# AdaLN transformer block: windowed attention, then a sign-weight GELU feed-forward

A Trainium2 kernel in raw Bass, and a series of changes to it. Each change is traced through the code, then its result is given.

`phase_a` runs attention over 8 batch blocks of 8 items each, and `phase_b` runs the feed-forward layer over 16 units of 512 tokens, reading the `x1` that `phase_a` stores. Each engine has its own instruction stream: sync moves data, the tensor engine multiplies into PSUM banks, scalar applies activations, vector does reductions and scalings, and GPSIMD does the remaining elementwise work. `batches` and `over_units` give every engine the same loop: a first step written out, a rolled `Fori` over pairs, and a written-out tail that drains the pipeline. Many buffers have two slots chosen by parity. Order between engines comes from semaphores, whose awaited counts inside the loops are computed from the block or unit number; on the vector engine `link` also waits for the instruction just issued.

## The inputs

The reference program's inputs, by name, type and shape:

~~~text
L0_attn_hidden_states: float32 [8, 1024, 256]
L0_attn_Wq: float32 [256, 256]
L0_attn_bq: float32 [256]
L0_attn_Wk: float32 [256, 256]
L0_attn_bk: float32 [256]
L0_attn_Wv: float32 [256, 256]
L0_attn_bv: float32 [256]
L0_attn_Wo: float32 [256, 256]
L0_attn_bo: float32 [256]
L0_ffn_w1: float32 [1024, 256]
L0_ffn_b1: float32 [1024]
L0_ffn_w2: float32 [256, 1024]
L0_ffn_b2: float32 [256]
L0_c: float32 [8, 256]
L0_wmod: float32 [256, 1536]
~~~

## The kernel

This version passes the check below. Parts that the changes do not touch are left out, as marked.

~~~python
from contextlib import ExitStack
import concourse.bass as bass
from concourse import mybir
ALU = mybir.AluOpType
ACT = mybir.ActivationFunctionType
AX = mybir.AxisListType.X
F32 = mybir.dt.float32
F32R = mybir.dt.float32r
P = 128
NB = 8
L = 1024
E = 256
EC = E // P
H = 16
D = E // H
WIN = 64
PAIRS = 4
HALF = L // 2
F = 1024
FC = F // P
ITEMS = 8
SCALE = float(D) ** -0.5
EPS = 1e-5
DVE_BEFORE, DVE_FIRST, DVE_STEPS = 16, 28, 29
F_BEFORE, F_STEPS = 4, 6
SA, CA, SB, CB = range(4)
MOD_BLOCKS = (0, 1, 3, 4)
TOK = 512
TT = TOK // P
def at_least(engine, sem, value):
    if isinstance(value, int) and value <= 0:
        return
    engine.wait_ge(sem, value)
def known_below(value, limit):
    return not isinstance(value, int) or value < limit
def known_from(value, limit):
    return not isinstance(value, int) or value >= limit
def batches(engine, iteration):
    iteration(0, 0)
    with engine.Fori(0, 2) as it:
        iteration(it * 2 + 1, 1)
        iteration(it * 2 + 2, 0)
    for b in range(5, NB + 1):
        iteration(b, b % 2)
def stage_count(b, k):
    return 12 * b + k
def small_count(name, b):
# ... lines 48 to 55 left out
    if isinstance(b, int) and b == NB - 1:
        return 8 * b - 1 + order + 1
    return 8 * b - 1 + order + 1
def adaln_block(nc, x, wq, bq, wk, bk, wv, bv, wo, bo, w1, w1t, b1, w2t, b2, ct, wmod, wkt, ident_in, hmask_in, out):
    x1 = nc.dram_tensor("x1_between", (NB, L, E), F32).ap()
    gates = nc.dram_tensor("gates_between", (NB, 2 * E), F32).ap()
    with ExitStack() as ctx:
        def sb(name, shape, dt=F32, stack=ctx):
            return stack.enter_context(nc.sbuf_tensor(name, shape, dt))
        def sem(name, stack=ctx):
            return stack.enter_context(nc.semaphore(name))
# ... lines 67 to 69 left out
        psum = [ctx.enter_context(nc.psum_tensor(f"bank{i}", [P, 512], F32)) for i in range(8)]
# ... lines 71 to 73 left out
def phase_a(nc, psum, ident, modt, neg_half, x, wq, bq, wk, bk, wv, bv, wo, bo, ct, wmod, wkt, ident_in, hmask_in,
            gates, x1):
    with ExitStack() as ctx:
        def sb(name, shape, dt=F32):
            return ctx.enter_context(nc.sbuf_tensor(name, shape, dt))
        def sem(name):
            return ctx.enter_context(nc.semaphore(name))
        WQ, WK, WV, WO = range(4)
# ... lines 82 to 103 left out
        h_hi = sb("h_hi", [P, EC, L], F32R)
        h_lo = sb("h_lo", [P, EC, L], F32R)
        k_full = sb("k_full", [P, HALF])
        k_parts = sb("k_parts", [P, 2, EC, HALF], F32R)
        k_diag = [sb(f"k_diag{c}", [P, 2, 2, 4, HALF], F32R) for c in range(EC)]
        q_full = sb("q_full", [P, HALF])
        q_stack = sb("q_stack", [P, 4, PAIRS, 3, WIN], F32R)
        v_diag = sb("v_diag", [P, 2, 2 * PAIRS, H // 2, 2 * D])
        prob = sb("prob", [P, 4, 512])
        row_max = sb("row_max", [P, 2, 8])
        row_sum = sb("row_sum", [P, 2, 8])
        row_inv = sb("row_inv", [P, 2, 8])
        prob_t = sb("prob_t", [P, 2, 512])
        ctx_full = sb("ctx_full", [P, HALF])
        ctx_hi = sb("ctx_hi", [P, EC, HALF], F32R)
        ctx_lo = sb("ctx_lo", [P, EC, HALF], F32R)
        attn_tmp = sb("attn_tmp", [P, 512])
        gate_now = sb("gate_now", [P, E])
        gated_bias = sb("gated_bias", [P, E])
        h_tok = sb("h_tok", [P, EC])
# ... lines 124 to 170 left out
        stage_full = sem("stage_full")
        stage_free = sem("stage_free")
        h_lo_ready = sem("h_lo_ready")
        k_lo_ready = sem("k_lo_ready")
        k_diag_loaded = [sem(f"k_diag_loaded{c}") for c in range(EC)]
        q_lo_ready = sem("q_lo_ready")
        score_full = sem("score_full")
        shifted = sem("shifted")
        exp_done = sem("exp_done")
        inv_ready = sem("inv_ready")
        prob_ready = sem("prob_ready")
        turned_full = sem("turned_full")
# ... lines 183 to 196 left out
        N_ROLLED = 6
# ... lines 198 to 205 left out
        def lagging(b, i, lag):
            n, j = (b, i - lag) if i >= lag else (b - 1, i - lag + ITEMS)
            return (n, j) if known_from(n, 0) and known_below(n, NB) else None
        block = ctx.enter_context(nc.Block())
        @block.sync
        def _(sp):
            def load_x(dst, loaded, b):
                for dram, tile in transfers(x[b], dst):
                    sp.dma_start(tile, dram).then_inc(loaded, 16)
            def load_gate(b):
                row = gates[b:b + 1, 0:E] if isinstance(b, int) else gates[bass.ds(b, 1), 0:E]
                sp.dma_start(gate_now[:], row.broadcast_to([P, E])).then_inc(gate_loaded, 16)
            def spread_keys(b, c):
                at_least(sp, score_full, ITEMS * b - ITEMS + 4 + 4 * c)
                at_least(sp, k_lo_ready, (b + 1) * 2 + c - 1)
                for head in range(8):
                    for dup in range(2):
                        to = 64 * dup + D * (head % 4)
                        sp.dma_start(k_diag[c][to:to + D, :, head // 4, head % 4, :].bitcast(F32),
                                     k_parts[D * head:D * head + D, :, c, :].bitcast(F32)).then_inc(k_diag_loaded[c], 16)
            load_x(x_ln, x_ln_loaded, 0)
            sp.dma_start(c_t[:], ct.rearrange("(c p) b -> p c b", p=P)).then_inc(mod_loaded, 16)
            sp.dma_start(wmod_sb, wmod.rearrange("(c p) n -> p c n", p=P)).then_inc(mod_loaded, 16)
            for dst, src in (
                (ident[:], ident_in),
                (w_k, wk.rearrange("(c p) n -> p c n", p=P)),
                (w_q[:], wq.rearrange("(c p) n -> p c n", p=P)),
                (w_v[:], wv.rearrange("(c p) n -> p c n", p=P)),
                (w_o, wo.rearrange("(c p) n -> p c n", p=P)),
                (w_kt[:], wkt.rearrange("(c p) n -> p c n", p=P)),
                (hmask[:], hmask_in),
                (bias_q[:], bq),
                (bias_k[:], bk),
                (bias_v[:], bv),
                (bias_o[:], bo.rearrange("(a n) -> a n", a=1).broadcast_to([P, E])),
            ):
                sp.dma_start(dst, src).then_inc(setup_loaded, 16)
            at_least(sp, gates_ready, 1)
            sp.dma_start(gates, gate_rows).then_inc(gates_stored, 16)
            at_least(sp, xn_ready, 2)
            load_x(x_ln, x_ln_loaded, 1)
            at_least(sp, zeroed, 2)
            spread_keys(0, 0)
            at_least(sp, weights_ready, 1)
            load_x(x_res, x_res_loaded, 0)
            at_least(sp, gates_stored, 16)
            load_gate(0)
            def iteration(b, par):
                if known_below(b, NB):
                    spread_keys(b, 1)
                if known_below(b, NB - 1):
                    spread_keys(b + 1, 0)
                if known_below(b, NB - 2):
                    at_least(sp, xn_ready, 2 * b + 4)
                    load_x(x_ln, x_ln_loaded, b + 2)
                if known_from(b, 1):
                    at_least(sp, res_added, 4 * b)
                    for dram, tile in transfers(x1[b - 1], x_res):
                        sp.dma_start(dram, tile).then_inc(x1_stored, 16)
                    if known_below(b, NB):
                        at_least(sp, x1_stored, 16 * N_ROLLED * b)
                        load_x(x_res, x_res_loaded, b)
                        load_gate(b)
            batches(sp, iteration)
            at_least(sp, x1_stored, 16 * N_ROLLED * NB)
# ... lines 271 to 280 left out
            def stage_bank(b, k):
                at_least(pe, stage_free, stage_count(b, k) - 2)
                return stage[k % 2]
            def small_bank(name, b):
                at_least(pe, small_free, small_count(name, b) - 1)
                return small
# ... lines 287 to 357 left out
            def global_out(b):
                bank = small_bank("out", b)
                exact(bank[:, 0:E], [(g_hi[:, c, :], g_lo[:, c, :]) for c in range(EC)],
                      [(w_hi[:, WO, c, :], w_lo[:, WO, c, :]) for c in range(EC)]).then_inc(small_full, 1)
# ... lines 362 to 433 left out
            def iteration(b, par):
                old = rest(b)
                new = stage_one(b + 1) if known_below(b, NB - 1) else [[]] * ITEMS
                for i in range(ITEMS):
                    if known_below(b, NB):
                        scores(b, i)
                    if (at := lagging(b, i, 2)) is not None:
                        turn_probs(*at)
                    if (at := lagging(b, i, 3)) is not None:
                        mix(*at, par if i >= 3 else 1 - par)
                    for step in old[i] + new[i]:
                        step()
# ... lines 446 to 466 left out
        def _(act):
            def filled(b, k):
                at_least(act, stage_full, stage_count(b, k))
                return stage[k % 2]
            def modulate(b, par, half, c, k):
# ... lines 472 to 477 left out
                nc.scalar.activation(h_hi[:, c, cols], bank[:], ACT.Identity, scale=scale,
                                     bias=shift).then_inc(stage_free, 1)
            def take_keys(b, c, k):
                bank = filled(b, k)
# ... lines 482 to 484 left out
                nc.scalar.activation(k_parts[:, 0, c, :], bank[:], ACT.Identity,
                                     bias=bias_k[:, c:c + 1]).then_inc(stage_free, 1)
            def take_queries(b, c, k):
                bank = filled(b, k)
# ... lines 489 to 491 left out
                for g in range(2):
                    rows = slice(64 * g, 64 * g + 64)
                    done = nc.scalar.activation(q_stack[rows, 2 * c + g, :, 0:3:2, :],
                                                bank[rows, :].rearrange("r (p a q) -> r p a q", a=2, q=WIN),
                                                ACT.Identity, bias=bias_q[rows, c:c + 1])
                done.then_inc(stage_free, 1)
            def take_values(b, par_b, two, k):
                bank = filled(b, k)
# ... lines 500 to 502 left out
                for par in range(2):
                    src = bank[64 * par:64 * par + 64, :].rearrange("k (p j h d) -> k p j h d", p=2, j=H // 2, h=2)
                    for h2 in range(2):
                        dst = v_diag[64 * h2:64 * h2 + 64, par_b, 4 * two + par:4 * two + par + 3:2, :,
                                     D * h2:D * h2 + D]
                        done = nc.scalar.copy(dst, src[:, :, :, h2, :])
                done.then_inc(stage_free, 1)
            def take_global_scores(b, half, k):
                bank = filled(b, k)
# ... lines 512 to 514 left out
                nc.scalar.activation(g_score[:, half * HALF:(half + 1) * HALF], bank[0:H, :], ACT.Identity,
                                     bias=key_bias[:, 0:1]).then_inc(stage_free, 1)
            def global_exp(b):
                at_least(act, g_shift_ready, b + 1)
                nc.scalar.activation(g_score[:], g_score[:], ACT.Exp, scale=SCALE,
                                     bias=g_shift[:, 0:1]).then_inc(g_exp_done, 1)
            def exponentials(b, i):
                at_least(act, shifted, ITEMS * b + i + 1)
                nc.scalar.activation(prob[:, i % 4, :], prob[:, i % 4, :], ACT.Exp, scale=SCALE).then_inc(exp_done, 1)
            def copy_turned(b, i):
                at_least(act, turned_full, ITEMS * b + i + 1)
                at_least(act, mix_done, ITEMS * b + i - 1)
                nc.scalar.copy(prob_t[:, i % 2, :], turned[i % 2][:]).then_inc(turned_copied, 1)
# ... lines 528 to 535 left out
            def stage_one(b, par):
                return [
                    [],
                    [],
# ... lines 540 to 547 left out
            def iteration(b, par):
                new = stage_one(b + 1, 1 - par) if known_below(b, NB - 1) else [[]] * ITEMS
                cur = known_below(b, NB)
                for i in range(ITEMS):
                    if cur:
                        if i == 0:
                            global_exp(b)
                        exponentials(b, i)
                    if (at := lagging(b, i, 2)) is not None:
                        copy_turned(*at)
                    if i == 0 and cur:
                        take_queries(b, 1, 12)
                    if i == 2 and known_from(b, 1):
                        take_context(b - 1, 1)
                    if i == 6 and cur:
                        take_context(b, 0)
                    for step in new[i]:
                        step()
# ... lines 566 to 573 left out
        def _(dve):
            steps = {"at": 0}
            def link(instruction):
                steps["at"] = steps["at"] + 1
                instruction.then_inc(dve_step, 1)
                at_least(dve, dve_step, steps["at"])
            def emptied(name, b):
                at_least(dve, small_full, small_count(name, b))
            def shift_scores(b, i):
                rows = score[i % 2][:].rearrange("q (h k) -> q h k", k=WIN)
                at_least(dve, score_full, ITEMS * b + i + 1)
                link(nc.vector.reduce_max(row_max[:, i % 2, :], rows, AX))
                at_least(dve, turned_full, ITEMS * b + i - 3)
                nc.vector.tensor_tensor(prob[:, i % 4, :].rearrange("q (h k) -> q h k", k=WIN), rows,
                                        row_max[:, i % 2, :].unsqueeze(2).broadcast_to([P, 8, WIN]),
                                        ALU.subtract).then_inc(shifted, 1)
            def invert_sums(b, i):
                at_least(dve, exp_done, ITEMS * b + i + 1)
                link(nc.vector.reduce_sum(row_sum[:, i % 2, :], prob[:, i % 4, :].rearrange("q (h k) -> q h k", k=WIN), AX))
                at_least(dve, prob_ready, ITEMS * b + i - 1)
                nc.vector.reciprocal(row_inv[:, i % 2, :], row_sum[:, i % 2, :]).then_inc(inv_ready, 1)
            def statistics(b, tiles, half=None):
                for t in tiles:
                    at_least(dve, x_ln_loaded, 16 * N_ROLLED * (b + 1))
                    done = nc.vector.bn_stats(stats[:, t, :], x_ln[:, t, :])
                if half is None:
                    return
                link(done)
                at_least(dve, rstd_ready, 2 * b + half)
                nc.vector.memset(var_eps[:, 4 * half:4 * half + 4], EPS)
                for t in range(4 * half, 4 * half + 4):
                    done = nc.vector.bn_aggr(mean_var[:, t, :], stats[:, t, :])
                link(done)
                part = var_eps[:, 4 * half:4 * half + 4]
                nc.vector.tensor_tensor(part, part, mean_var[:, 4 * half:4 * half + 4, 1],
                                        ALU.add).then_inc(stats_ready, 1)
# ... lines 610 to 617 left out
            def pick_modulation(b, par):
                at = b if not isinstance(b, int) else b
                src = modt[:, SA:CA + 1, :, at:at + 1] if isinstance(b, int) else modt[:, SA:CA + 1, :, bass.ds(b, 1)]
                nc.vector.tensor_copy(mod_now[:, par, :, :],
                                      src.rearrange("p j c b -> p j (c b)")).then_inc(mod_now_ready, 1)
            def low_queries(b, c):
                at_least(dve, stage_free, stage_count(b, 7 + 5 * c))
                for g in range(2):
                    rows, other = slice(64 * g, 64 * g + 64), slice(64 - 64 * g, 128 - 64 * g)
                    done = nc.vector.tensor_tensor(
                        q_stack[other, 2 * c + g, :, 0:3:2, :],
                        q_full[rows, :].rearrange("r (p a q) -> r p a q", a=2, q=WIN),
                        q_stack[rows, 2 * c + g, :, 0:3:2, :].bitcast(F32), ALU.subtract)
                done.then_inc(q_lo_ready, 1)
            def token_h(b):
                at_least(dve, stage_free, stage_count(b, 5))
                at_least(dve, h_lo_ready, 4 * b + 4)
                if known_from(b, 1):
                    emptied("query", b - 1)
                nc.vector.tensor_tensor(h_tok[:].unsqueeze(2), h_hi[:, :, L - 1:L].bitcast(F32),
                                        h_lo[:, :, L - 1:L].bitcast(F32), ALU.add).then_inc(h_tok_ready, 1)
            def take_query(b):
                emptied("query", b)
                link(nc.vector.tensor_tensor(q_tok[:], small[:, 0:EC], bias_q[:], ALU.add))
                nc.vector.tensor_tensor(q_heads[:], hmask[:], q_tok[:].unsqueeze(2).broadcast_to([P, EC, H]),
                                        ALU.mult).then_inc(small_free, 1)
            def take_direction(b):
                emptied("direction", b)
                nc.vector.tensor_copy(key_bias[:], small[0:H, 2 * H:2 * H + 1])
                both = small[:, 0:2 * H].rearrange("p (e h) -> p e h", e=EC)
                link(nc.vector.tensor_copy(key_hi[:], both))
                nc.vector.tensor_tensor(key_lo[:], both, key_hi[:].bitcast(F32), ALU.subtract).then_inc(small_free, 1)
            def global_shift(b):
                at_least(dve, stage_free, stage_count(b, 10))
                link(nc.vector.reduce_max(g_max[:], g_score[:], AX))
                nc.vector.tensor_scalar_mul(g_shift[:], g_max[:], -SCALE).then_inc(g_shift_ready, 1)
            def global_probs(b):
                at_least(dve, g_exp_done, b + 1)
                link(nc.vector.reduce_sum(g_sum[:], g_score[:], AX))
                link(nc.vector.reciprocal(g_inv[:], g_sum[:]))
                nc.vector.tensor_scalar_mul(g_score[:], g_score[:], g_inv[:, 0:1]).then_inc(g_prob_ready, 1)
            def take_turn(b):
                emptied("turn", b)
                nc.vector.tensor_copy(g_prob_t[:].rearrange("p t h -> p (t h)"),
                                      small[:, 0:8 * H]).then_inc(small_free, 1)
# ... lines 663 to 724 left out
            def iteration(b, par):
                if not isinstance(b, int) or 1 <= b < NB:
                    steps["at"] = DVE_BEFORE + DVE_FIRST + DVE_STEPS * (b - 1)
                for i in range(ITEMS):
                    if known_below(b, NB):
                        shift_scores(b, i)
                        if i == 0:
                            global_probs(b)
                    if (at := lagging(b, i, 1)) is not None:
                        invert_sums(*at)
                    slot_steps(b, par, i)
# ... lines 736 to 772 left out
        @block.gpsimd
        def _(pool):
            def power(b, half):
                at_least(pool, stats_ready, 2 * b + half + 1)
                at_least(pool, xn_ready, 2 * b - 1 + half)
                cols = slice(4 * half, 4 * half + 4)
                nc.gpsimd.tensor_tensor(rstd[:, cols], var_eps[:, cols], neg_half[:],
                                        ALU.pow).then_inc(rstd_ready, 1)
            def low_h(b, half, c):
                at_least(pool, stage_free, stage_count(b, (1 if half == 0 else 4) + c))
                cols = slice(half * HALF, (half + 1) * HALF)
                nc.gpsimd.tensor_tensor(h_lo[:, c, cols], h_full[:, c, :], h_hi[:, c, cols].bitcast(F32),
                                        ALU.subtract).then_inc(h_lo_ready, 1)
            def low_keys(b, c):
                at_least(pool, stage_free, stage_count(b, 3 + 3 * c))
                nc.gpsimd.tensor_tensor(k_parts[:, 1, c, :], k_full[:], k_parts[:, 0, c, :].bitcast(F32),
                                        ALU.subtract).then_inc(k_lo_ready, 1)
            def low_context(b, c):
                at_least(pool, ctx_hi_ready, 2 * b + c + 1)
                nc.gpsimd.tensor_tensor(ctx_lo[:, c, :], ctx_full[:], ctx_hi[:, c, :].bitcast(F32),
                                        ALU.subtract).then_inc(ctx_lo_ready, 1)
            def normalise_probs(b, i):
                at_least(pool, inv_ready, ITEMS * b + i + 1)
                rows = prob[:, i % 4, :].rearrange("q (h k) -> q h k", k=WIN)
                nc.gpsimd.tensor_tensor(rows, rows, row_inv[:, i % 2, :].unsqueeze(2).broadcast_to([P, 8, WIN]),
                                        ALU.mult).then_inc(prob_ready, 1)
            def gate_bias(b):
                at_least(pool, gate_loaded, 16 * b + 16)
                nc.gpsimd.tensor_tensor(gated_bias[:], bias_o[:], gate_now[:], ALU.mult).then_inc(res_added, 1)
            def add_bias(b):
                nc.gpsimd.tensor_tensor(x_res[:], x_res[:], gated_bias[:].unsqueeze(1).broadcast_to([P, 8, E]),
                                        ALU.add).then_inc(bias_added, 1)
                at_least(pool, bias_added, b + 1)
            def add_out(name, b, first, tiles):
                at_least(pool, small_free, small_count(name, b))
                at_least(pool, x_res_loaded, 16 * N_ROLLED * (b + 1))
                part = x_res[:, first:first + tiles, :].rearrange("p t e -> p (t e)")
                nc.gpsimd.tensor_tensor(part, part, attn_tmp[:, 0:tiles * E], ALU.add).then_inc(res_added, 1)
# ... lines 811 to 841 left out
            def iteration(b, par):
                for i in range(ITEMS):
                    if (at := lagging(b, i, 1)) is not None:
                        normalise_probs(*at)
                    slot_steps(b, i)
            nc.gpsimd.memset(k_diag[0][:].bitcast(F32), 0.0).then_inc(zeroed, 1)
            at_least(pool, stack_zeroed, 1)
            power(0, 0)
            power(0, 1)
            at_least(pool, mod_full, 1)
            nc.gpsimd.memset(v_diag[:], 0.0).then_inc(v_zeroed, 1)
            low_h(0, 0, 0)
# ... lines 854 to 858 left out
            low_keys(0, 1)
            batches(pool, iteration)
def phase_b(nc, psum, ident, modt, neg_half, w1, w1t, b1, w2t, b2, gates, x1, out):
    units = NB * L // TOK
    x1_units = x1.rearrange("b (u t p) e -> (b u) p t e", p=P, t=TT)
    out_units = out.rearrange("b (u t p) e -> (b u) p t e", p=P, t=TT)
    with ExitStack() as ctx:
        def sb(name, shape, dt=F32):
            return ctx.enter_context(nc.sbuf_tensor(name, shape, dt))
        def sem(name):
            return ctx.enter_context(nc.semaphore(name))
# ... lines 870 to 881 left out
        bias2 = sb("bias2", [P, E])
        x_in = sb("x_in", [P, 2, TT, E])
        stats = sb("f_stats", [P, TT, 6])
        mean_var = sb("f_mean_var", [P, TT, 2])
        var_eps = sb("f_var_eps", [P, TT])
        rstd = sb("f_rstd", [P, TT])
        x_n = sb("f_x_n", [P, TT, E])
        mod_now = sb("f_mod_now", [P, 2, 2, EC])
        gate_now = sb("f_gate_now", [P, 2, E])
        out_scale = sb("out_scale", [P, 2, E])
        out_bias = sb("out_bias", [P, E])
# ... lines 893 to 895 left out
        g_full = sb("g_full", [P, 2, TOK])
        act_hi = sb("act_hi", [P, 2, FC, TOK], F32R)
        act_lo = sb("act_lo", [P, 2, FC, TOK], F32R)
        y_tmp = sb("y_tmp", [P, 2, E])
        y = sb("y", [P, 2, TT, E])
        hidden = psum[0:4]
        turned = psum[4:6]
        result = psum[6:8]
        w_loaded = sem("w_loaded")
        x_in_loaded = [sem(f"x_in_loaded{i}") for i in range(2)]
        f_gate_loaded = [sem(f"f_gate_loaded{i}") for i in range(2)]
        y_stored = [sem(f"y_stored{i}") for i in range(2)]
        signs_ready = sem("signs_ready")
        abs_ready = sem("abs_ready")
        ones_ready = sem("ones_ready")
        alpha2_full = sem("alpha2_full")
        alphas_ready = sem("alphas_ready")
        f_step = sem("f_step")
        f_stats_ready = sem("f_stats_ready")
        f_rstd_ready = sem("f_rstd_ready")
# ... lines 916 to 920 left out
        hidden_full = sem("hidden_full")
        gelu_done = sem("gelu_done")
        act_lo_ready = sem("act_lo_ready")
        result_full = sem("result_full")
        scaled = sem("scaled")
        y_started = sem("y_started")
        y_ready = sem("y_ready")
        scale_ready = sem("scale_ready")
        out_bias_ready = sem("out_bias_ready")
        def moved_before(v, par):
            return 8 * (v - par)
        def over_units(engine, iteration):
            iteration(0, 0, 0)
            with engine.Fori(0, (units - 2) // 2) as it:
                iteration(it * 2 + 1, 1, it)
                iteration(it * 2 + 2, 0, it + 1)
            iteration(units - 1, 1, (units - 1) // 2)
            iteration(units, 0, units // 2)
        block = ctx.enter_context(nc.Block())
        @block.sync
        def _(sp):
            def load(v, par, batch):
                src = x1_units[v] if isinstance(v, int) else x1_units[bass.ds(v, 1)].rearrange(
                    "u p t e -> (u p) t e")
                row = gates[batch:batch + 1, E:2 * E] if isinstance(batch, int) else gates[bass.ds(batch, 1), E:2 * E]
                sp.dma_start(x_in[:, par, :, :], src).then_inc(x_in_loaded[par], 16)
                sp.dma_start(gate_now[:, par, :], row.broadcast_to([P, E])).then_inc(f_gate_loaded[par], 16)
            load(0, 0, 0)
            for dst, src in (
                (w1t_raw[:], w1t.rearrange("(c p) n -> p c n", p=P)),
                (w1_raw[:], w1.rearrange("(c p) n -> p c n", p=P)),
                (w2t_raw[:], w2t.rearrange("(c p) n -> p c n", p=P)),
                (bias1[:], b1),
                (bias2[:], b2.rearrange("(a n) -> a n", a=1).broadcast_to([P, E])),
            ):
                sp.dma_start(dst, src).then_inc(w_loaded, 16)
            def iteration(v, par, batch):
                if known_below(v, units - 1):
                    at_least(sp, y_started, v)
                    load(v + 1, 1 - par, batch + 1 if par else batch)
                if known_from(v, 1):
                    at_least(sp, y_ready, TT * v)
                    dst = out_units[v - 1] if isinstance(v, int) else out_units[bass.ds(v - 1, 1)].rearrange(
                        "u p t e -> (u p) t e")
                    sp.dma_start(dst, y[:, 1 - par, :, :]).then_inc(y_stored[1 - par], 16)
            over_units(sp, iteration)
            at_least(sp, y_stored[0], 16 * units // 2)
            at_least(sp, y_stored[1], 16 * units // 2)
        @block.tensor
        def _(pe):
            def turn_x(v, c):
                at_least(pe, f_xn_ready, v + 1)
                at_least(pe, f_h_hi_ready, 2 * v + c - 1)
                for t in range(TT):
                    done = nc.tensor.transpose(turned[c][:, t * P:(t + 1) * P], x_n[:, t, c * P:(c + 1) * P],
                                               ident[:])
                done.then_inc(f_turned_full, 1)
            def up(v, par, f):
                if f == 0:
                    at_least(pe, f_h_hi_ready, 2 * v + 2)
                    at_least(pe, f_h_lo_ready, 2 * v + 2)
                at_least(pe, gelu_done, FC * v + f - 3)
                for e in range(EC):
                    for h in (h_hi, h_lo):
                        done = nc.tensor.matmul(hidden[f % 4][:], w1_sign[:, e, f * P:(f + 1) * P],
                                                h[:, par, e, :], start=e == 0 and h is h_hi,
                                                stop=e == EC - 1 and h is h_lo)
                done.then_inc(hidden_full, 1)
            def down(v, par, t):
                at_least(pe, act_lo_ready, FC * v + FC)
                at_least(pe, scaled, TT * v + max(t - 1, 0))
                for f in range(FC):
                    for a in (act_hi, act_lo):
                        done = nc.tensor.matmul(result[t % 2][:, 0:E], a[:, par, f, t * P:(t + 1) * P],
                                                w2_sign[:, f, :], start=f == 0 and a is act_hi,
                                                stop=f == FC - 1 and a is act_lo)
                done.then_inc(result_full, 1)
            def iteration(v, par, batch):
                cur, prev = known_below(v, units), known_from(v, 1)
                for f in range(FC):
                    if cur:
                        up(v, par, f)
                    if f % 2 == 1 and prev:
                        down(v - 1, 1 - par, f // 2)
                    if f in (5, 6) and known_below(v, units - 1):
                        turn_x(v + 1, f - 5)
            turn_x(0, 0)
            turn_x(0, 1)
            at_least(pe, signs_ready, 1)
            at_least(pe, abs_ready, 1)
            for f in range(FC):
                done = nc.tensor.matmul(result[0][:, 0:E], mean_ones[:], w2_abs[:, f, :], start=f == 0, stop=f == FC - 1)
            done.then_inc(alpha2_full, 1)
            at_least(pe, alphas_ready, 1)
            over_units(pe, iteration)
        @block.scalar
        def _(act):
            def modulate(v, par, c):
                at_least(act, f_turned_full, 2 * v + c + 1)
                at_least(act, f_mod_ready, v + 1)
                at_least(act, f_h_lo_ready, 2 * v + c - 1)
                shift, scale = mod_now[:, par, 0, c:c + 1], mod_now[:, par, 1, c:c + 1]
                nc.scalar.activation(h_full[:, c, :], turned[c][:], ACT.Identity, scale=scale, bias=shift)
                nc.scalar.activation(h_hi[:, par, c, :], turned[c][:], ACT.Identity, scale=scale,
                                     bias=shift).then_inc(f_h_hi_ready, 1)
            def gelu(v, par, f):
                at_least(act, hidden_full, FC * v + f + 1)
                at_least(act, act_lo_ready, FC * v + f - 1)
                if f == 0:
                    at_least(act, result_full, TT * v - TT)
                done = nc.scalar.activation(g_full[:, f % 2, :], hidden[f % 4][:], ACT.Gelu,
                                            scale=alpha1[:, f:f + 1], bias=bias1[:, f:f + 1])
                if f % 2 == 0:
                    done = nc.scalar.activation(act_hi[:, par, f, :], hidden[f % 4][:], ACT.Gelu,
                                                scale=alpha1[:, f:f + 1], bias=bias1[:, f:f + 1])
                done.then_inc(gelu_done, 1)
            def iteration(v, par, batch):
                for f in range(FC):
                    if known_below(v, units):
                        gelu(v, par, f)
                    if f in (6, 7) and known_below(v, units - 1):
                        modulate(v + 1, 1 - par, f - 6)
            at_least(act, w_loaded, 16 * 5)
            nc.scalar.activation(w1_sign[:], w1t_raw[:], ACT.Sign)
            nc.scalar.activation(w2_sign[:], w2t_raw[:], ACT.Sign).then_inc(signs_ready, 1)
            modulate(0, 0, 0)
            modulate(0, 0, 1)
            at_least(act, alphas_ready, 1)
            over_units(act, iteration)
        @block.vector
        def _(dve):
            steps = {"at": 0}
            def link(instruction):
                steps["at"] = steps["at"] + 1
                instruction.then_inc(f_step, 1)
                at_least(dve, f_step, steps["at"])
            def statistics(v, par):
                at_least(dve, x_in_loaded[par], moved_before(v, par) + 16)
                for t in range(TT):
                    done = nc.vector.bn_stats(stats[:, t, :], x_in[:, par, t, :])
                link(done)
                nc.vector.memset(var_eps[:], EPS)
                for t in range(TT):
                    done = nc.vector.bn_aggr(mean_var[:, t, :], stats[:, t, :])
                link(done)
                nc.vector.tensor_tensor(var_eps[:], var_eps[:], mean_var[:, :, 1], ALU.add).then_inc(f_stats_ready, 1)
            def normalise(v, par):
                at_least(dve, f_rstd_ready, v + 1)
                at_least(dve, f_turned_full, 2 * v)
                for t in range(TT):
                    done = nc.vector.tensor_scalar(x_n[:, t, :], x_in[:, par, t, :], mean_var[:, t, 0:1],
                                                   rstd[:, t:t + 1], ALU.subtract, ALU.mult)
                done.then_inc(f_xn_ready, 1)
            def pick_modulation(v, par, batch):
                src = modt[:, SB:CB + 1, :, batch:batch + 1] if isinstance(batch, int) else modt[
                    :, SB:CB + 1, :, bass.ds(batch, 1)]
                nc.vector.tensor_copy(mod_now[:, par, :, :],
                                      src.rearrange("p j c b -> p j (c b)")).then_inc(f_mod_ready, 1)
            def low_activation(v, par, f):
                at_least(dve, gelu_done, FC * v + f + 1)
                if f % 2 == 1:
                    link(nc.vector.tensor_copy(act_hi[:, par, f, :], g_full[:, f % 2, :]))
                nc.vector.tensor_tensor(act_lo[:, par, f, :], g_full[:, f % 2, :],
                                        act_hi[:, par, f, :].bitcast(F32), ALU.subtract).then_inc(act_lo_ready, 1)
            def scale_result(v, par, t):
                at_least(dve, result_full, TT * v + t + 1)
                at_least(dve, y_ready, TT * v + max(t - 1, 0))
                if t == 0:
                    at_least(dve, scale_ready, v + 1)
                nc.vector.tensor_tensor(y_tmp[:, t % 2, :], result[t % 2][:, 0:E], out_scale[:, par, :],
                                        ALU.mult).then_inc(scaled, 1)
            def iteration(v, par, batch):
                if not isinstance(v, int) or 1 <= v < units:
                    steps["at"] = F_BEFORE + F_STEPS * v
                cur, prev, nxt = known_below(v, units), known_from(v, 1), known_below(v, units - 1)
                for f in range(FC):
                    if cur:
                        low_activation(v, par, f)
                    if f % 2 == 1 and prev:
                        scale_result(v - 1, 1 - par, f // 2)
                    if f == 2 and nxt:
                        pick_modulation(v + 1, 1 - par, batch + 1 if par else batch)
                        statistics(v + 1, 1 - par)
                    if f == 4 and nxt:
                        normalise(v + 1, 1 - par)
# ... lines 1106 to 1109 left out
            at_least(dve, w_loaded, 16 * 5)
            for dst, src in ((w2_abs, w2t_raw), (w1_abs, w1_raw)):
                done = nc.vector.scalar_tensor_tensor(dst[:], src[:], -1.0, src[:], ALU.mult, ALU.max)
                if dst is w2_abs:
                    done.then_inc(abs_ready, 1)
            link(done)
            link(nc.vector.reduce_sum(w1_sum[:], w1_abs[:], AX))
            nc.vector.tensor_scalar_mul(alpha1[:], w1_sum[:], 1.0 / E)
            at_least(dve, alpha2_full, 1)
# ... lines 1119 to 1122 left out
        def _(pool):
            def power(v):
                at_least(pool, f_stats_ready, v + 1)
                at_least(pool, f_xn_ready, v)
                nc.gpsimd.tensor_tensor(rstd[:], var_eps[:], neg_half[:], ALU.pow).then_inc(f_rstd_ready, 1)
            def low_h(v, par, c):
                at_least(pool, f_h_hi_ready, 2 * v + c + 1)
                nc.gpsimd.tensor_tensor(h_lo[:, par, c, :], h_full[:, c, :], h_hi[:, par, c, :].bitcast(F32),
                                        ALU.subtract).then_inc(f_h_lo_ready, 1)
            def start_y(v, par):
                at_least(pool, f_gate_loaded[par], moved_before(v, par) + 16)
                at_least(pool, x_in_loaded[par], moved_before(v, par) + 16)
                at_least(pool, scaled, TT * v - TT)
                nc.gpsimd.tensor_tensor(out_scale[:, par, :], alpha2[:], gate_now[:, par, :],
                                        ALU.mult).then_inc(scale_ready, 1)
                nc.gpsimd.tensor_tensor(out_bias[:], bias2[:], gate_now[:, par, :], ALU.mult).then_inc(
                    out_bias_ready, 1)
                at_least(pool, out_bias_ready, v + 1)
                if known_from(v, 2):
                    at_least(pool, y_stored[par], moved_before(v, par))
                nc.gpsimd.tensor_tensor(y[:, par, :, :], x_in[:, par, :, :],
                                        out_bias[:].unsqueeze(1).broadcast_to([P, TT, E]),
                                        ALU.add).then_inc(y_started, 1)
            def add_result(v, par, t):
                at_least(pool, scaled, TT * v + t + 1)
                at_least(pool, y_started, v + 1)
                nc.gpsimd.tensor_tensor(y[:, par, t, :], y[:, par, t, :], y_tmp[:, t % 2, :],
                                        ALU.add).then_inc(y_ready, 1)
            def iteration(v, par, batch):
                cur, prev, nxt = known_below(v, units), known_from(v, 1), known_below(v, units - 1)
                for f in range(FC):
                    if f == 0 and cur:
                        start_y(v, par)
                    if f % 2 == 1 and prev:
                        add_result(v - 1, 1 - par, f // 2)
                    if f == 3 and nxt:
                        power(v + 1)
                    if f in (6, 7) and nxt:
                        low_h(v + 1, 1 - par, f - 6)
            power(0)
            low_h(0, 0, 0)
            low_h(0, 0, 1)
            at_least(pool, w_loaded, 16 * 5)
            at_least(pool, alphas_ready, 1)
            over_units(pool, iteration)
_X = "L0_attn_hidden_states"
def kernel(**inputs):
    import numpy as np
    import concourse.bacc as bacc
    from concourse.bass_utils import run_bass_kernel_spmd
    a = {name: np.ascontiguousarray(value) for name, value in inputs.items()}
# ... lines 1174 to 1177 left out
    def by_partition(v):
        return np.ascontiguousarray(v.reshape(-1, P).T)
    laid = {
        "x": a[_X], "wq": a["L0_attn_Wq"], "bq": by_partition(a["L0_attn_bq"]), "wk": a["L0_attn_Wk"], "bk": by_partition(a["L0_attn_bk"]),
# ... lines 1182 to 1188 left out
    args = [nc.dram_tensor(f"in_{n}", v.shape, F32, kind="ExternalInput").ap() for n, v in laid.items()]
    out = nc.dram_tensor("out", (NB, L, E), F32, kind="ExternalOutput").ap()
    adaln_block(nc, *args, out)
    result = run_bass_kernel_spmd(nc, [{f"in_{n}": v for n, v in laid.items()}], core_ids=[0])
    return result.results[0]["out"]
~~~

## The check

Each version is built for the chip and then run in the instruction-level simulator with its race detector on. The run must end, and the outputs must be finite and agree with the reference within bounds. A version can fail by a data race (a PSUM bank conflict among them), a semaphore race, a deadlock, NaN or inf, wrong values, a read of memory that it has not written, or a refusal by the build. The simulator fills memory that was never written with NaN and refuses most reads of bytes that still belong to an earlier tile.

## Change 1, to the kernel above

~~~diff
--- before.py
+++ after.py
@@ -931,11 +931,12 @@
             return 8 * (v - par)
         def over_units(engine, iteration):
             iteration(0, 0, 0)
-            with engine.Fori(0, (units - 2) // 2) as it:
+            iteration(1, 1, 0)
+            with engine.Fori(1, (units - 2) // 2) as it:
+                iteration(it * 2, 0, it)
                 iteration(it * 2 + 1, 1, it)
-                iteration(it * 2 + 2, 0, it + 1)
-            iteration(units - 1, 1, (units - 1) // 2)
-            iteration(units, 0, units // 2)
+            for v in range(units - 2, units + 1):
+                iteration(v, v % 2, v // 2)
         block = ctx.enter_context(nc.Block())
         @block.sync
         def _(sp):
@@ -988,7 +989,7 @@
                 done.then_inc(hidden_full, 1)
             def down(v, par, t):
                 at_least(pe, act_lo_ready, FC * v + FC)
-                at_least(pe, scaled, TT * v + max(t - 1, 0))
+                at_least(pe, scaled, TT * v + t - 1)
                 for f in range(FC):
                     for a in (act_hi, act_lo):
                         done = nc.tensor.matmul(result[t % 2][:, 0:E], a[:, par, f, t * P:(t + 1) * P],
~~~

The change peels unit 1 out of the rolled loop in `over_units`, so the loop body starts on an even unit, and lowers the `scaled` count that `down` awaits at `t == 0` by one. Two things are to be checked: whether `over_units` issues every unit once, in order, with matching `par` and `batch`, and whether the `scaled` count proves `scale_result` has finished reading `result[t % 2]` before `down` overwrites it.

`units` is `8 * 1024 // 512`, which is 16. The calls are unit 0, unit 1, then `it` from 1 to 6 giving units 2 to 13, then 14, 15 and 16. Each passes `par` equal to `v % 2` and `batch` equal to `v // 2`. On the vector engine `steps["at"]` is set from `v` alone, so the peeled unit 1 starts at 4 + 6 = 10. All 17 calls come once and in order.

Number the tiles `4 * v + t`. The previous user of `result[t % 2]` is two tiles back, and its `scale_result` makes increment `4 * v + t - 1` of `scaled`. The Trainium skill's PSUM page gives VectorE a strict FIFO queue, so the new count proves exactly that read. At `t == 0` the tile just before may still be read, but it sits in the other bank.

`down` receives `v - 1`. Unit 0 arrives as a plain integer, where -1 makes `at_least` return, and no earlier `scale_result` exists. The first register call is unit 1, awaiting 3, so no register count is negative.

Verdict: it passes the check.

Result: the version passed the check.

## Change 2, to the kernel above

~~~diff
--- before.py
+++ after.py
@@ -902,8 +902,8 @@
         turned = psum[4:6]
         result = psum[6:8]
         w_loaded = sem("w_loaded")
-        x_in_loaded = [sem(f"x_in_loaded{i}") for i in range(2)]
-        f_gate_loaded = [sem(f"f_gate_loaded{i}") for i in range(2)]
+        x_in_loaded = sem("x_in_loaded")
+        f_gate_loaded = sem("f_gate_loaded")
         y_stored = [sem(f"y_stored{i}") for i in range(2)]
         signs_ready = sem("signs_ready")
         abs_ready = sem("abs_ready")
@@ -927,8 +927,8 @@
         y_ready = sem("y_ready")
         scale_ready = sem("scale_ready")
         out_bias_ready = sem("out_bias_ready")
-        def moved_before(v, par):
-            return 8 * (v - par)
+        def known_before(v, limit):
+            return known_below(v, limit)
         def over_units(engine, iteration):
             iteration(0, 0, 0)
             with engine.Fori(0, (units - 2) // 2) as it:
@@ -943,8 +943,8 @@
                 src = x1_units[v] if isinstance(v, int) else x1_units[bass.ds(v, 1)].rearrange(
                     "u p t e -> (u p) t e")
                 row = gates[batch:batch + 1, E:2 * E] if isinstance(batch, int) else gates[bass.ds(batch, 1), E:2 * E]
-                sp.dma_start(x_in[:, par, :, :], src).then_inc(x_in_loaded[par], 16)
-                sp.dma_start(gate_now[:, par, :], row.broadcast_to([P, E])).then_inc(f_gate_loaded[par], 16)
+                sp.dma_start(x_in[:, par, :, :], src).then_inc(x_in_loaded, 16)
+                sp.dma_start(gate_now[:, par, :], row.broadcast_to([P, E])).then_inc(f_gate_loaded, 16)
             load(0, 0, 0)
             for dst, src in (
                 (w1t_raw[:], w1t.rearrange("(c p) n -> p c n", p=P)),
@@ -956,6 +956,7 @@
                 sp.dma_start(dst, src).then_inc(w_loaded, 16)
             def iteration(v, par, batch):
                 if known_below(v, units - 1):
+                    at_least(sp, x_in_loaded, 16 * v + 16)
                     at_least(sp, y_started, v)
                     load(v + 1, 1 - par, batch + 1 if par else batch)
                 if known_from(v, 1):
@@ -1055,7 +1056,7 @@
                 instruction.then_inc(f_step, 1)
                 at_least(dve, f_step, steps["at"])
             def statistics(v, par):
-                at_least(dve, x_in_loaded[par], moved_before(v, par) + 16)
+                at_least(dve, x_in_loaded, 16 * v + 16)
                 for t in range(TT):
                     done = nc.vector.bn_stats(stats[:, t, :], x_in[:, par, t, :])
                 link(done)
@@ -1130,8 +1131,8 @@
                 nc.gpsimd.tensor_tensor(h_lo[:, par, c, :], h_full[:, c, :], h_hi[:, par, c, :].bitcast(F32),
                                         ALU.subtract).then_inc(f_h_lo_ready, 1)
             def start_y(v, par):
-                at_least(pool, f_gate_loaded[par], moved_before(v, par) + 16)
-                at_least(pool, x_in_loaded[par], moved_before(v, par) + 16)
+                at_least(pool, f_gate_loaded, 16 * v + 16)
+                at_least(pool, x_in_loaded, 16 * v + 16)
                 at_least(pool, scaled, TT * v - TT)
                 nc.gpsimd.tensor_tensor(out_scale[:, par, :], alpha2[:], gate_now[:, par, :],
                                         ALU.mult).then_inc(scale_ready, 1)
@@ -1139,10 +1140,12 @@
                     out_bias_ready, 1)
                 at_least(pool, out_bias_ready, v + 1)
                 if known_from(v, 2):
-                    at_least(pool, y_stored[par], moved_before(v, par))
+                    at_least(pool, y_stored[par], y_count(v, par))
                 nc.gpsimd.tensor_tensor(y[:, par, :, :], x_in[:, par, :, :],
                                         out_bias[:].unsqueeze(1).broadcast_to([P, TT, E]),
                                         ALU.add).then_inc(y_started, 1)
+            def y_count(v, par):
+                return 8 * (v - par)
             def add_result(v, par, t):
                 at_least(pool, scaled, TT * v + t + 1)
                 at_least(pool, y_started, v + 1)
~~~

The change replaces the per-parity pairs `x_in_loaded` and `f_gate_loaded` with one semaphore each, and makes the sync engine await `x_in_loaded` before each further `load`. Two things are to be checked: whether `f_gate_loaded` reaching `16 * v + 16` proves that unit `v`'s row is in `gate_now`, and whether at most one `x_in` transfer is in flight on `x_in_loaded` at any time.

At unit 1 the sync engine awaits `x_in_loaded` at 32 and `y_started` at 1, then issues `load(2, 0, 1)`. The count `y_started` = 1 comes from `start_y(0)`, which awaited `f_gate_loaded` at 16, so it speaks at most of unit 0's row. `x_in_loaded` counts the other transfer of each `load`. Unit 1's row can therefore still be in flight when unit 2's row is sent off on the same `f_gate_loaded`.

The DMA page of the Trainium skill says that a transfer's 16 increments come from engines that finish independently, and that two transfers in flight on one semaphore can fill each other's count. After unit 0's 16, ten increments from unit 1 and six from unit 2 also make 32. `start_y(1)` then reads `gate_now[:, 1, :]` before it has fully landed.

For `x_in_loaded`, `load(v + 1)` stands behind `16 * v + 16`, the full count of units 0 to `v`. At most one such transfer is in flight, and that place holds. The wait on `f_gate_loaded` at 32 remains ambiguous: a semaphore race.

Verdict: it fails with a semaphore race.

Result: the version failed with a semaphore race.

~~~text
SemaphoreRace: Pool (I-7108) waits for semaphore $147 f_gate_loaded >= 32, which can be met by SP (I-5813) (incremented it to 32) and also by SP (I-5844) (incremented it to 48): on hardware the wait may pass after either.
~~~

## Change 3, on top of change 1

~~~diff
--- before.py
+++ after.py
@@ -1085,7 +1085,7 @@
                                         act_hi[:, par, f, :].bitcast(F32), ALU.subtract).then_inc(act_lo_ready, 1)
             def scale_result(v, par, t):
                 at_least(dve, result_full, TT * v + t + 1)
-                at_least(dve, y_ready, TT * v + max(t - 1, 0))
+                at_least(dve, y_ready, TT * v + t - 1)
                 if t == 0:
                     at_least(dve, scale_ready, v + 1)
                 nc.vector.tensor_tensor(y_tmp[:, t % 2, :], result[t % 2][:, 0:E], out_scale[:, par, :],
~~~

The change lowers by one the `y_ready` count that `scale_result` awaits at `t == 0`, leaving the other tiles' counts as they were. Two things are to be checked: whether `y_ready` at `TT * v + t - 1` proves `add_result` has finished reading `y_tmp[:, t % 2, :]` before it is rewritten, and whether the count stays non-negative wherever `v` is a loop register in `over_units`.

`scale_result(v, par, t)` writes `y_tmp[:, t % 2, :]`, and `add_result` reads it on GPSIMD and increments `y_ready`. Numbering tiles `4 * v + t`, the last reader of the slot is two tiles back, and its increment is number `4 * v + t - 1`. For `t == 0` that is tile 2 of unit `v - 1`, increment `4 * v - 1`; for `t == 1` it is tile 3, increment `4 * v`. Each GPSIMD core takes instructions in FIFO order and an instruction completes only when all eight are done, so the increments follow tile order and the count proves the read. At `t == 0` tile 3 of the previous unit may still be read, but it lies in `y_tmp[:, 1, :]`.

`iteration` calls `scale_result(v - 1, ...)`. In the version it starts from, unit 1 is a plain call, so unit 0 gives the integer -1, `at_least` returns, and `y_tmp` has no earlier reader. `Fori(1, 7)` starts at `v` = 2, hence unit 1 and a count of 3; its last `v`, 13, gives 47. Every register count is positive.

Verdict: it passes the check.

Result: the version passed the check.
